# A change to a kernel

A Trainium2 kernel in raw Bass. Each change is traced through the code before it is run; then its result is given, and at the end why.

## The inputs

From the reference program:

~~~python
kernel_name = 'mk_audio_tower_d2_tok_audfeat1024_r4_0099a7'
~~~

The reference program's inputs, by name, type and shape:

~~~text
x: float32 [64, 256, 256]
L0_tok_conv_w: float32 [256, 256, 16]
L0_tok_conv_b: float32 [256]
L0_tok_proj_w: float32 [256, 768]
L0_tok_proj_b: float32 [256]
L0_tok_ln_g: float32 [256]
L0_tok_ln_b: float32 [256]
L0_tok_pos_table: float32 [4096, 256]
L0_attn_time_decay: float32 [256]
L0_attn_time_first: float32 [256]
L0_attn_time_mix_k: float32 [256]
L0_attn_time_mix_v: float32 [256]
L0_attn_time_mix_r: float32 [256]
L0_attn_Wk: float32 [256, 256]
L0_attn_Wv: float32 [256, 256]
L0_attn_Wr: float32 [256, 256]
L0_attn_Wo: float32 [256, 256]
L0_ffn_gate_w: float32 [256, 8]
L0_ffn_gate_b: float32 [8]
L0_ffn_expert_w: float32 [8, 256, 256]
L0_ffn_expert_b: float32 [8, 256]
L1_attn_w_ih_0: float32 [1024, 256]
L1_attn_w_hh_0: float32 [1024, 256]
L1_attn_b_0: float32 [1024]
L1_attn_w_ih_1: float32 [1024, 256]
L1_attn_w_hh_1: float32 [1024, 256]
L1_attn_b_1: float32 [1024]
L1_attn_proj_w: float32 [256, 256]
L1_attn_proj_b: float32 [256]
L1_attn_ln_g: float32 [256]
L1_attn_ln_b: float32 [256]
L1_ffn_w_gate: float32 [704, 256]
L1_ffn_w_up: float32 [704, 256]
L1_ffn_w_down: float32 [256, 704]
~~~

## The kernel

This version passes the check below. Parts that the changes do not touch are left out, as marked.

~~~python
from contextlib import ExitStack
import concourse.bass as bass
from concourse import mybir
F32 = mybir.dt.float32
I32 = mybir.dt.int32
ALU = mybir.AluOpType
ACT = mybir.ActivationFunctionType
AX_X = mybir.AxisListType.X
P = 128
SEQ, T, D = 64, 16, 256
BS = 16
ROWS = SEQ * T
TILES = ROWS // P
DC = D // P
CH = 4
CR = ROWS // CH
CT = CR // P
KQ = 4
G = 2
GR = ROWS // G
GT = GR // P
GS = SEQ // G
TP = T + 1
E = 8
INNER = 704
HALF = INNER // 2
IC = (INNER + P - 1) // P
GU = 2 * INNER // P
WP = T - 2
BLK = 16
WN = -(-(GU * D + DC * INNER) // (WP * BLK)) * BLK
EPS = 1e-5
RSQRT_SEED = float(0x5F3759DF)
STICKY = 1.0 - 2.0 ** -23
MAGIC = 2.0 ** 22
def program(nc, a, out):
    with ExitStack() as ctx:
        def sb(name, shape, dt=F32):
            return ctx.enter_context(nc.sbuf_tensor(name, shape, dt))
        def sem(name):
            return ctx.enter_context(nc.semaphore(name))
        arena = sb("arena", [P, 32768])
        xin = arena[:, 0:16384].rearrange("p (s k c r) -> p s k c r", s=2, k=BS, c=DC)
        convw = arena[:, 16384:24576].rearrange("p (k c o) -> p k c o", k=BS, c=DC)
        dev = arena[:, 24576:32768].rearrange("p (b k r) -> p b k r", b=4, k=BS)
        lstm_w = arena[:, 0:8192].rearrange("p (w c u m) -> p w c u m", w=4, c=DC, u=DC)
        w_ff = arena[:, 8192:8192 + WP * WN]
# ... lines 48 to 61 left out
        wgu_t = arena[:, 13472:16288].rearrange("p (c i) -> p c i", c=DC)
        xtp = sb("xtp", [P, DC, SEQ, TP])
        xt = arena[:, 28800:30848].rearrange("p (c r) -> p c r", c=DC)
# ... lines 65 to 75 left out
        xn = sb("xn", [P, TILES, D])
        ident = sb("ident", [P, P])
# ... lines 78 to 94 left out
        ff = arena[:, 21920:24736].rearrange("p (a i) -> p a i", a=4)
# ... lines 96 to 98 left out
        bsc = arena[:, 32384:32768].rearrange("p (a b) -> p a b", a=2)
        ps = ctx.enter_context(nc.psum_tensor("ps", [P, 8, 512], F32))
        yt = comb[:, :, :, :].rearrange("p a b c -> p (a b c)")[:, 0:2048].rearrange("p (c s t) -> p c s t", c=DC, s=SEQ)
        hqt = comb[:, :, :, :].rearrange("p a b c -> p (a b c)")[:, 2048:2048 + IC * P].rearrange("p (c r) -> p c r", c=IC)
        res = mean[:, :, :]
        xflat = xtp[:, :, :, :].rearrange("p c s t -> p (c s t)")
        xtp4 = xflat[:, 0:2048].rearrange("p (j d) -> p j d", j=TILES)
        x_in = [[sem(f"x_in{s}_{q}") for q in range(KQ)] for s in range(2)]
        convw_in = [sem(f"convw_in{q}") for q in range(KQ)]
        small_in = sem("small_in")
        attw_in = sem("attw_in")
        experts_in = sem("experts_in")
        ffw_in = sem("ffw_in")
# ... lines 112 to 128 left out
        offset_added = sem("offset_added")
# ... lines 130 to 161 left out
        hT_ready = [sem("h0T_ready"), sem("h1T_ready")]
        x_used = sem("x_used")
        wq_part = sem("wq_part")
        wq_diff = sem("wq_diff")
        wq_ready = sem("wq_ready")
        wq_turned = sem("wq_turned")
        wqt_ready = sem("wqt_ready")
        state_zero = sem("state_zero")
# ... lines 170 to 177 left out
        lp_ready = sem("lp_ready")
        lp_bias = sem("lp_bias")
        gelu_ready = sem("gelu_ready")
        xq_ready = sem("xq_ready")
        xqt_turned = sem("xqt_turned")
        xqt_ready = sem("xqt_ready")
        gu_ready = sem("gu_ready")
        silu_ready = sem("silu_ready")
        gu_used = sem("gu_used")
        hq_ready = sem("hq_ready")
        hqt_turned = sem("hqt_turned")
        hqt_ready = sem("hqt_ready")
        down_ready = sem("down_ready")
        res_ready = sem("res_ready")
        dve_chain = sem("dve_chain")
        pool_chain = sem("pool_chain")
        act_chain = sem("act_chain")
        def bc(ap, shape):
            return ap.to_broadcast(shape)
        block = ctx.enter_context(nc.Block())
        @block.sync
        def _(sp):
            def load_convw(q):
                sp.dma_start(convw[:, q * 4:q * 4 + 4], a["convw"][:, q * 4:q * 4 + 4]).then_inc(convw_in[q], 16)
            load_convw(0)
            for q in range(KQ):
                sp.dma_start(xin[:, 0, q * 4:q * 4 + 4], a["x"][0, q]).then_inc(x_in[0][q], 16)
            for q in range(1, KQ):
                load_convw(q)
            for q in range(KQ):
                sp.dma_start(xin[:, 1, q * 4:q * 4 + 4], a["x"][1, q]).then_inc(x_in[1][q], 16)
            sp.dma_start(attw[:], a["attw"]).then_inc(attw_in, 16)
            for c in range(2, CH):
                for q in range(KQ):
                    if q == 0:
                        sp.wait_ge(conv_ready, c - 1)
                        sp.wait_ge(max_ready, c - 1)
                        sp.wait_ge(dev_ready, 4 * (c - 1))
                    sp.dma_start(xin[:, c % 2, q * 4:q * 4 + 4], a["x"][c, q]).then_inc(x_in[c % 2][q], 16)
            sp.wait_ge(conv_ready, CH)
            sp.wait_ge(max_ready, CH)
            sp.wait_ge(dev_ready, 4 * CH)
            sp.wait_ge(ss_ready, 4 * CH)
            sp.dma_start(experts, a["experts"]).then_inc(experts_in, 16)
            sp.dma_start(w_gu, a["w_gu"]).then_inc(ffw_in, 16)
            sp.dma_start(w_dn, a["w_dn"]).then_inc(ffw_in, 16)
            sp.dma_start(lstm_w, a["lstm_w"]).then_inc(lstm_in, 16)
            sp.wait_ge(wo_ready, G)
            for l in range(2):
                for u in range(DC):
                    sp.dma_start(lbias[u * SEQ:(u + 1) * SEQ, l], a[f"l_b{l}"][u:u + 1].to_broadcast([SEQ, 4 * P])
                                 ).then_inc(lstm_bias_in, 16)
            for j in range(TILES):
                sp.wait_ge(res_ready, j + 1)
                sp.dma_start(out[j], res[:, j % 2, 0:D]).then_inc(out_done[j % 2], 16)
            for s in range(2):
                sp.wait_ge(out_done[s], 8 * TILES)
        @block.gpsimd
        def _(pool):
            count = [0]
            def link(ins):
                count[0] += 1
                ins.then_inc(pool_chain, 1)
                pool.wait_ge(pool_chain, count[0])
# ... lines 242 to 288 left out
            for n in range(GT * E):
# ... lines 290 to 293 left out
                pool.tensor_tensor(h[:, j], h[:, j], scaled[:, n % 6], ALU.add).then_inc(scaled_used, 1)
            def step_input(t, slot):
                for cc in range(DC):
                    ins = pool.tensor_copy(xstep[:, slot, cc], xt[:, cc, bass.ds(t * SEQ, SEQ)])
                ins.then_inc(xstep_ready, 1)
            def keep_state(t, slot):
                pool.wait_ge(hT_ready[1], t + 2)
                pool.tensor_copy(yt[:, :, :, bass.ds(t, 1)], hT[1][:, slot].unsqueeze(3)).then_inc(y_copied, 1)
            pool.wait_ge(xt3_ready, G)
            step_input(0, 0)
            step_input(1, 1)
            for j in range(TILES):
                ins = pool.tensor_tensor(h[:, j], h[:, j], rows[:, 5, :], ALU.add)
            ins.then_inc(offset_added, 1)
            with pool.Fori(1, T - 2, 2) as t:
                pool.wait_ge(x_used, t)
                step_input(t + 1, 0)
                keep_state(t - 1, 0)
                pool.wait_ge(x_used, t + 1)
                step_input(t + 2, 1)
                keep_state(t, 1)
            keep_state(T - 2, 0)
            keep_state(T - 1, 1)
        @block.scalar
        def _(act_e):
            e = act_e
            NS = [0]
            def small(dst, src):
                NS[0] += 1
                e.dma_start(dst, src).then_inc(small_in, 16)
            e.wait_ge(x_in[0][KQ - 1], 16)
            small(cols[:], a["cols"])
            small(projw[:], a["projw"])
# ... lines 327 to 406 left out
            def lstm_act(l, n):
                e.wait_ge(l_pre[l], n)
                G_, A_ = gat[:, l], act[:, l]
                e.activation(A_[:, 0:256], G_[:, 0:256], ACT.Exp).then_inc(l_act[l], 1)
                e.activation(A_[:, 256:384], G_[:, 256:384], ACT.Tanh).then_inc(l_act[l], 1)
                e.activation(A_[:, 384:512], G_[:, 384:512], ACT.Tanh, scale=0.5).then_inc(l_act[l], 1)
            def lstm_tanh(l, n):
                e.wait_ge(l_cell[l], n)
                e.activation(ltmp[:, l, 3, :], cst[:, l], ACT.Tanh).then_inc(l_tanh[l], 1)
            def keep_turned(l, n, slot):
                e.wait_ge(h_turned[l], n)
                if l == 1:
                    e.wait_ge(y_copied, n)
                e.activation(hT[l][:, slot].rearrange("p c b -> p (c b)"), ps[:, 4 + l, 0:P], ACT.Identity
                             ).then_inc(hT_ready[l], 1)
            def lstm_wave(w, slot):
                lstm_act(0, w + 1)
                lstm_tanh(0, w + 1)
                lstm_act(1, w)
                keep_turned(0, w + 1, slot)
                lstm_tanh(1, w)
            lstm_act(0, 1)
            lstm_tanh(0, 1)
# ... lines 430 to 445 left out
            for n in range(6):
# ... lines 447 to 454 left out
                else:
                    e.activation(wd_t[:, 4, :], ps[:, 6, 0:D], ACT.Identity).then_inc(wqt_ready, 1)
                    ins = e.activation(wd_t[0:64, 5, :], ps[0:64, 6, D:2 * D], ACT.Identity)
                ins.then_inc(wqt_ready, 1)
            for i in range(TILES // 2):
                e.wait_ge(xqt_turned, i + 1)
                e.activation(xt[:, :, 2 * i * P:(2 * i + 2) * P], ps[:, 4 + i].rearrange("p (c r) -> p c r", c=DC),
                             ACT.Identity).then_inc(xqt_ready, 1)
            for j in range(TILES):
                for hf in range(2):
                    n = 2 * j + hf
                    e.wait_ge(gu_ready, n + 1)
                    if n >= 1:
                        e.wait_ge(gu_used, n)
                    e.activation(ff[:, 3, hf * HALF:(hf + 1) * HALF], ps[:, 2 * (n % 2), 0:HALF],
                                 ACT.Silu).then_inc(silu_ready, 1)
                e.wait_ge(hqt_turned, j + 1)
                if j:
                    e.wait_ge(down_ready, j)
                e.activation(hqt[:, 0:4, :].rearrange("p a b -> p (a b)"), ps[:, 4], ACT.Identity).then_inc(hqt_ready, 1)
                e.activation(hqt[:, 4, :], ps[:, 5, 0:P], ACT.Identity).then_inc(hqt_ready, 1)
                e.activation(hqt[0:64, 5, :], ps[0:64, 5, P:2 * P], ACT.Identity).then_inc(hqt_ready, 1)
        @block.vector
        def _(e):
            count = [0]
            def link(ins):
                count[0] += 1
                ins.then_inc(dve_chain, 1)
                e.wait_ge(dve_chain, count[0])
            def stats(src, j0, n):
                for j in range(j0, j0 + n):
                    e.bn_stats(bst[:, j], src(j)).then_inc(dve_chain, 1)
                count[0] += n
                e.wait_ge(dve_chain, count[0])
                for j in range(j0, j0 + n):
                    e.bn_aggr(mv[:, j], bst[:, j]).then_inc(dve_chain, 1)
                count[0] += n
                e.wait_ge(dve_chain, count[0])
            def rsqrt(j0, n):
                v, y, t = rs[:, 0, j0:j0 + n], rs[:, 1, j0:j0 + n], rs[:, 2, j0:j0 + n]
                link(e.tensor_scalar(v, mv[:, j0:j0 + n, 1], EPS, None, ALU.add))
                link(e.tensor_scalar(t.bitcast(I32), v.bitcast(I32), 1, None, ALU.logical_shift_right))
                link(e.tensor_scalar(y.bitcast(I32), t.bitcast(I32), -1.0, RSQRT_SEED, ALU.mult, ALU.add))
                for _ in range(3):
                    link(e.tensor_tensor(t, y, y, ALU.mult))
                    link(e.scalar_tensor_tensor(t, t, -0.5, v, ALU.mult, ALU.mult))
                    link(e.scalar_tensor_tensor(y, t, 1.5, y, ALU.add, ALU.mult))
            def normalize(dst, src, j):
                return e.tensor_scalar(dst, src, mv[:, j, 0:1], rs[:, 1, j:j + 1], ALU.subtract, ALU.mult)
            def layernorm(dst, src, j0, n, done):
                stats(src, j0, n)
                rsqrt(j0, n)
                for j in range(j0, j0 + n):
                    normalize(dst(j), src(j), j).then_inc(done, 1)
            def links(ins, last):
                ins.then_inc(dve_chain, 1)
                count[0] += 1
                if last:
                    e.wait_ge(dve_chain, count[0])
# ... lines 514 to 533 left out
                layernorm(xj, hj, j0, GT, xn1_ready)
            def sums(c):
                for q in range(KQ):
                    e.wait_ge(x_in[c % 2][q], 16 * (c // 2 + 1))
                s = mean[:, c % 2]
                link(e.tensor_reduce(s, xin[:, c % 2].rearrange("p k c r -> p (c r) k"), AX_X, ALU.add))
                e.tensor_scalar(s, s, 1.0 / BS, None, ALU.mult).then_inc(mean_ready, 1)
            def maxima(c):
                if c >= 2:
                    e.wait_ge(proj_ready, c - 1)
                e.tensor_reduce(comb[:, c % 2, 4:6].rearrange("p c r -> p (c r)"),
                                xin[:, c % 2].rearrange("p k c r -> p (c r) k"), AX_X, ALU.max).then_inc(max_ready, 1)
            def square_sums(c):
                for u in range(4):
# ... lines 548 to 662 left out
                        e.wait_ge(expert_used[1], n + 1)
            def third_norm(g):
                layernorm(lambda j: xn[:, j], lambda j: h[:, j], GT * g, GT, xn3_ready)
            def fp4(x, n, tmp, s, ready):
                nb = n // BLK
                xb = x.rearrange("p (b k) -> p b k", k=BLK)
                tb = tmp.rearrange("p (b k) -> p b k", k=BLK)
                scale, inv = bsc[:, s, 0:nb], bsc[:, s, nb:2 * nb]
                link(e.tensor_reduce(scale, xb, AX_X, ALU.max, apply_absolute_value=True))
                link(e.tensor_scalar(scale, scale, 1.0 / 6.0, 1e-12, ALU.mult, ALU.max))
                link(e.reciprocal(inv, scale))
                link(e.tensor_scalar(inv, inv, STICKY, None, ALU.mult))
                link(e.tensor_tensor(xb, xb, bc(inv.unsqueeze(2), [P, nb, BLK]), ALU.mult))
                link(e.tensor_scalar(tmp.bitcast(I32), x.bitcast(I32), 0x7F800000, 0x00400000,
                                     ALU.bitwise_and, ALU.bitwise_or))
                link(e.tensor_scalar(tmp, tmp, 1.5, MAGIC, ALU.max, ALU.mult))
                link(e.tensor_tensor(x, x, tmp, ALU.add))
                link(e.tensor_tensor(x, x, tmp, ALU.subtract))
                e.tensor_tensor(xb, xb, bc(scale.unsqueeze(2), [P, nb, BLK]), ALU.mult).then_inc(ready, 1)
            mixes(0)
            weighted_values(0)
            scans(0)
# ... lines 685 to 701 left out
            def lstm_pre(l, n, bank):
                e.wait_ge(l_sum[l], n)
                e.tensor_tensor(gat[:, l], ps[:, bank], lbias[:, l], ALU.add).then_inc(l_pre[l], 1)
            def lstm_cell(l, n):
                ei, ef, tg, to = (act[:, l, 128 * i:128 * (i + 1)] for i in range(4))
                e.wait_ge(l_act[l], n * 3 - 2)
                e.tensor_tensor(ltmp[:, l, 0], ef, cst[:, l], ALU.mult).then_inc(cell_part[l], 1)
                e.wait_ge(l_act[l], n * 3 - 1)
                e.tensor_tensor(ltmp[:, l, 1], ei, tg, ALU.mult).then_inc(cell_part[l], 1)
                e.wait_ge(cell_part[l], n * 3 - 1)
                e.tensor_tensor(cst[:, l], ltmp[:, l, 0], ltmp[:, l, 1], ALU.add).then_inc(l_cell[l], 1)
                e.wait_ge(l_act[l], n * 3)
                e.tensor_scalar(ltmp[:, l, 2], act[:, l, 384:512], 0.5, 0.5, ALU.mult, ALU.add).then_inc(cell_part[l], 1)
                e.wait_ge(l_tanh[l], n)
                e.wait_ge(cell_part[l], n * 3)
                e.tensor_tensor(hrow[:, l], ltmp[:, l, 2], ltmp[:, l, 3], ALU.mult).then_inc(l_h[l], 1)
            wf_scale, wf_inv, wf_tmp = bsc[:, 0, 0:WN // BLK], bsc[:, 1, 0:WN // BLK], xflat[:, 0:WN]
            def weights_unit(p):
                xb = w_ff.rearrange("p (b k) -> p b k", k=BLK)[:, bass.ds(p * (WN // BLK), WN // BLK)]
                e.tensor_reduce(wf_scale, xb, AX_X, ALU.max, apply_absolute_value=True).then_inc(wq_part, 1)
                e.wait_ge(wq_part, p * 8 + 1)
                e.tensor_scalar(wf_scale, wf_scale, 1.0 / 6.0, 1e-12, ALU.mult, ALU.max).then_inc(wq_part, 1)
                e.wait_ge(wq_part, p * 8 + 2)
                e.reciprocal(wf_inv, wf_scale).then_inc(wq_part, 1)
                e.wait_ge(wq_part, p * 8 + 3)
                e.tensor_scalar(wf_inv, wf_inv, STICKY, None, ALU.mult).then_inc(wq_part, 1)
                e.wait_ge(wq_part, p * 8 + 4)
                e.tensor_tensor(xb, xb, bc(wf_inv.unsqueeze(2), [P, WN // BLK, BLK]), ALU.mult).then_inc(wq_part, 1)
            def weights_round(p):
                xb = w_ff.rearrange("p (b k) -> p b k", k=BLK)[:, bass.ds(p * (WN // BLK), WN // BLK)]
                x = w_ff[:, bass.ds(p * WN, WN)]
                e.wait_ge(wq_part, p * 8 + 5)
                e.tensor_scalar(wf_tmp.bitcast(I32), w_ff.bitcast(I32)[:, bass.ds(p * WN, WN)], 0x7F800000, 0x00400000,
                                ALU.bitwise_and, ALU.bitwise_or).then_inc(wq_part, 1)
                e.wait_ge(wq_part, p * 8 + 6)
                e.tensor_scalar(wf_tmp, wf_tmp, 1.5, MAGIC, ALU.max, ALU.mult).then_inc(wq_part, 1)
                e.wait_ge(wq_part, p * 8 + 7)
                e.tensor_tensor(x, x, wf_tmp, ALU.add).then_inc(wq_part, 1)
                e.wait_ge(wq_part, p * 8 + 8)
                e.tensor_tensor(x, x, wf_tmp, ALU.subtract).then_inc(wq_diff, 1)
                e.wait_ge(wq_diff, p + 1)
                e.tensor_tensor(xb, xb, bc(wf_scale.unsqueeze(2), [P, WN // BLK, BLK]), ALU.mult).then_inc(wq_ready, 1)
            e.wait_ge(ffw_in, 32)
            e.wait_ge(ffpad_made, 1)
            e.wait_ge(lstm_bias_in, 64)
            lstm_pre(0, 1, 0)
            lstm_cell(0, 1)
            with e.Fori(1, T - 2, 2) as t:
                for k in range(2):
                    lstm_pre(0, t + (k + 1), 1 - k)
                    lstm_cell(0, t + (k + 1))
                    weights_unit(t + (k - 1))
                    lstm_pre(1, t + k, 2 + k)
                    lstm_cell(1, t + k)
                    weights_round(t + (k - 1))
            lstm_pre(0, T, 1)
            lstm_cell(0, T)
            for n in (T - 1, T):
# ... lines 760 to 762 left out
                e.wait_ge(lp_ready, j // 2 + 1)
                e.tensor_tensor(xtp4[:, j], ps[:, j // 2, (j % 2) * D:(j % 2 + 1) * D], rows[:, 3, :],
                                ALU.add).then_inc(lp_bias, 1)
            e.wait_ge(offset_added, 1)
            for g in range(G):
                j0, xj = GT * g, (lambda j: xn[:, j])
                for j in range(j0, j0 + GT):
                    e.wait_ge(gelu_ready, j + 1)
                    links(e.tensor_tensor(xn[:, j], xn[:, j], xtp4[:, j], ALU.add), j == j0 + GT - 1)
                stats(xj, j0, GT)
                rsqrt(j0, GT)
                affine(xj, lambda j: xtp4[:, j], rows[:, 4, :], lambda j: h[:, j], lambda j: h[:, j], j0, GT)
                stats(lambda j: h[:, j], j0, GT)
                rsqrt(j0, GT)
                for j in range(j0, j0 + GT):
                    links(normalize(xn[:, j], h[:, j], j), j == j0 + GT - 1)
                fp4(xn[:, j0:j0 + GT].rearrange("p j d -> p (j d)"), GT * D,
                    xflat[:, j0 * D:(j0 + GT) * D], 0, xq_ready)
                e.wait_ge(xq_ready, g + 1)
            for j in range(TILES):
                for hf in range(2):
                    n = 2 * j + hf
                    e.wait_ge(silu_ready, n + 1)
                    if hf == 0 and j:
                        e.wait_ge(hqt_turned, j)
                    x = ff[:, 0, hf * HALF:(hf + 1) * HALF]
                    e.tensor_tensor(x, ff[:, 3, hf * HALF:(hf + 1) * HALF], ps[:, 2 * (n % 2) + 1, 0:HALF],
                                    ALU.mult).then_inc(gu_used, 1)
                    e.wait_ge(gu_used, n + 1)
                    fp4(x, HALF, ff[:, 1, 0:HALF], hf, hq_ready)
                    e.wait_ge(hq_ready, n + 1)
                e.wait_ge(down_ready, j + 1)
                if j >= 2:
                    e.wait_ge(out_done[j % 2], 16 * (j // 2))
                e.tensor_tensor(res[:, j % 2, 0:D], h[:, j], ps[:, 6 + j % 2, 0:D], ALU.add).then_inc(res_ready, 1)
        @block.tensor
        def _(e):
            def chain(dst, pairs):
                for i, (w, x) in enumerate(pairs):
                    ins = e.matmul(dst, w, x, start=(i == 0), stop=(i == len(pairs) - 1))
                return ins
# ... lines 804 to 822 left out
            for c in range(CH):
                if c >= 2:
                    e.wait_ge(conv_used, 2 * (c - 1))
                for k in range(BS):
                    if k % 4 == 0:
                        e.wait_ge(x_in[c % 2][k // 4], 16 * (c // 2 + 1))
                        if c == 0:
                            e.wait_ge(convw_in[k // 4], 16)
                    for cc in range(DC):
# ... lines 832 to 868 left out
            def turn_group(g, done):
                for cc in range(DC):
                    for i in range(GT):
                        ins = e.transpose(ps[:, 6 + cc, i * P:(i + 1) * P],
                                          xn[:, GT * g + i, cc * P:(cc + 1) * P], ident[:])
                ins.then_inc(done, 1)
# ... lines 875 to 924 left out
                turn_group(g, xt3_turned)
            e.wait_ge(lstm_in, 16)
            def turn_weights():
                e.wait_ge(wq_ready, WP)
                for n in range(3):
                    if n:
                        e.wait_ge(wqt_ready, n)
                    for cc in range(DC):
                        for i in range(min(4, GU - 4 * n)):
                            ins = e.transpose(ps[:, 4 + cc, i * P:(i + 1) * P], w_gu[:, 4 * n + i, cc * P:(cc + 1) * P], ident[:])
                    ins.then_inc(wq_turned, 1)
                e.wait_ge(wqt_ready, 3)
                for i in range(3):
                    for k in range(2):
                        ic = 2 * i + k
                        w = min(P, INNER - ic * P)
                        for c in range(DC):
                            ins = e.transpose(ps[0:w, 4 + i, k * D + c * P:k * D + (c + 1) * P],
                                              w_dn[:, c, ic * P:ic * P + w], ident[:])
                    ins.then_inc(wq_turned, 1)
# ... lines 945 to 950 left out
            def input_part(t, slot):
                e.wait_ge(xstep_ready, t + 1)
                products(slot, 0, xstep[:, slot], True, False).then_inc(x_used, 1)
            def recurrent0(t, slot):
                e.wait_ge(hT_ready[0], t + 1)
                products(slot, 1, hT[0][:, 1 - slot], False, True).then_inc(l_sum[0], 1)
            def layer1(t, slot):
                e.wait_ge(hT_ready[0], t + 2)
                products(2 + slot, 2, hT[0][:, slot], True, False)
                e.wait_ge(hT_ready[1], t + 1)
                products(2 + slot, 3, hT[1][:, 1 - slot], False, True).then_inc(l_sum[1], 1)
            def turn_state(l, n):
                e.wait_ge(l_h[l], n)
                e.transpose(ps[:, 4 + l, 0:P], hrow[:, l], ident[:]).then_inc(h_turned[l], 1)
            input_part(0, 0)
            recurrent0(0, 0)
            input_part(1, 1)
            turn_state(0, 1)
            recurrent0(1, 1)
            layer1(0, 0)
            input_part(2, 0)
            turn_state(0, 2)
            with e.Fori(2, T - 2, 2) as t:
                for k in range(2):
                    recurrent0(t + k, k)
                    turn_state(1, t + (k - 1))
                    layer1(t + (k - 1), 1 - k)
                    input_part(t + (k + 1), 1 - k)
                    turn_state(0, t + (k + 1))
            for t in (T - 2, T - 1):
                recurrent0(t, t % 2)
                turn_state(1, t - 1)
                layer1(t - 1, (t - 1) % 2)
                if t + 1 < T:
                    input_part(t + 1, (t + 1) % 2)
                turn_state(0, t + 1)
            turn_state(1, T - 1)
            layer1(T - 1, 1)
            turn_state(1, T)
# ... lines 990 to 994 left out
                if j % 2:
                    ins.then_inc(lp_ready, 1)
            turn_weights()
            e.wait_ge(wqt_ready, 7)
            for i in range(TILES // 2):
                e.wait_ge(xq_ready, i // 2 + 1)
                for cc in range(DC):
                    for k in range(2):
                        ins = e.transpose(ps[:, 4 + i, cc * D + k * P:cc * D + (k + 1) * P],
                                          xn[:, 2 * i + k, cc * P:(cc + 1) * P], ident[:])
                ins.then_inc(xqt_turned, 1)
            e.wait_ge(wqt_ready, 7)
            def gate_up(j):
                if j % 2 == 0:
                    e.wait_ge(xqt_ready, j // 2 + 1)
                for hf in range(2):
                    n = 2 * j + hf
                    if n >= 2:
                        e.wait_ge(gu_used, n - 1)
                    for k in range(2):
                        ins = chain(ps[:, 2 * (n % 2) + k, 0:HALF],
                                    [(xt[:, cc, j * P:(j + 1) * P],
                                      wgu_t[:, cc, k * INNER + hf * HALF:k * INNER + (hf + 1) * HALF])
                                     for cc in range(DC)])
                    ins.then_inc(gu_ready, 1)
            gate_up(0)
            for j in range(TILES):
                if j + 1 < TILES:
                    gate_up(j + 1)
                e.wait_ge(hq_ready, 2 * j + 2)
                if j == 0:
                    e.wait_ge(xqt_ready, TILES // 2)
                else:
                    e.wait_ge(hqt_ready, 3 * j)
                for ic in range(IC):
                    w = min(P, INNER - ic * P)
                    ins = e.transpose(ps[0:w, 4 + ic // 4, (ic % 4) * P:(ic % 4 + 1) * P],
                                      ff[:, 0, ic * P:ic * P + w], ident[:])
                ins.then_inc(hqt_turned, 1)
                e.wait_ge(hqt_ready, 3 * j + 3)
                if j >= 2:
                    e.wait_ge(res_ready, j - 1)
                pairs = [(hqt[0:min(P, INNER - ic * P), ic], wd_t[0:min(P, INNER - ic * P), ic]) for ic in range(IC)]
                chain(ps[:, 6 + j % 2, 0:D], pairs).then_inc(down_ready, 1)
NSMALL = 20
def kernel(**inputs):
    import numpy as np
# ... lines 1042 to 1044 left out
    def halves(w):
        return w.reshape(w.shape[0] // P, P, w.shape[1]).transpose(1, 0, 2)
# ... lines 1047 to 1080 left out
    aps = {k: nc.dram_tensor("in_" + k, v.shape, mybir.dt.from_np(v.dtype), kind="ExternalInput").ap() for k, v in arrays.items()}
    out = nc.dram_tensor("out", (TILES, P, D), F32, kind="ExternalOutput").ap()
# ... lines 1083 to 1086 left out
~~~

## The check

Each version is built for the chip and then run in the instruction-level simulator with its race detector on. The run must end, and the outputs must be finite and agree with the reference within bounds. A version can fail by a data race, a semaphore race, a deadlock, NaN or inf, wrong values, a read of memory that it has not written, or a refusal by the build. The simulator fills memory that was never written with NaN and refuses most reads of bytes that still belong to an earlier tile. The race detector takes semaphore waits and drains, with what follows from them, as order. Queue order serves between TensorE's matmuls and transposes, except in the row-tile case below; on another engine it does not order a compute instruction's write after an earlier compute instruction's read, whatever the distance. It also counts as data races, when nothing orders them, two engines on one PSUM bank and 32-partition quadrant, reads included; two matmuls from different row tiles of one tiling mode into one bank and quadrant; and two Pool instructions in which different Q7 cores both read or both write the same 16 partitions, the cores being counted from each operand's start partition. A wait on an engine's compute instruction covers its earlier compute instructions. Most reads of SBUF or PSUM bytes last written under another tensor's name are refused, padding included.

## Change 1, to the kernel above

~~~diff
--- before.py
+++ after.py
@@ -25,6 +25,7 @@
 INNER = 704
 HALF = INNER // 2
 IC = (INNER + P - 1) // P
+GB = -(-2 * INNER // 512)
 GU = 2 * INNER // P
 WP = T - 2
 BLK = 16
@@ -100,10 +101,15 @@
         ps = ctx.enter_context(nc.psum_tensor("ps", [P, 8, 512], F32))
         yt = comb[:, :, :, :].rearrange("p a b c -> p (a b c)")[:, 0:2048].rearrange("p (c s t) -> p c s t", c=DC, s=SEQ)
         hqt = comb[:, :, :, :].rearrange("p a b c -> p (a b c)")[:, 2048:2048 + IC * P].rearrange("p (c r) -> p c r", c=IC)
+        bscf = bsc[:, :, :].rearrange("p a b -> p (a b)")
+        wf_scale = [bsc[:, 0, 0:WN // BLK], bsc[:, 0, 64:64 + WN // BLK]]
+        wf_inv = bsc[:, 1, 0:WN // BLK]
         res = mean[:, :, :]
         xflat = xtp[:, :, :, :].rearrange("p c s t -> p (c s t)")
+        wf_tmp, wf_x = xflat[:, 0:WN], xflat[:, WN:2 * WN]
         xtp4 = xflat[:, 0:2048].rearrange("p (j d) -> p j d", j=TILES)
         x_in = [[sem(f"x_in{s}_{q}") for q in range(KQ)] for s in range(2)]
+        first_in = [sem("first_in0"), sem("first_in1")]
         convw_in = [sem(f"convw_in{q}") for q in range(KQ)]
         small_in = sem("small_in")
         attw_in = sem("attw_in")
@@ -162,8 +168,17 @@
         hT_ready = [sem("h0T_ready"), sem("h1T_ready")]
         x_used = sem("x_used")
         wq_part = sem("wq_part")
+        wq_inv = sem("wq_inv")
+        wq_unit = sem("wq_unit")
+        wq_bits = sem("wq_bits")
+        wq_magic = sem("wq_magic")
+        wq_sum = sem("wq_sum")
         wq_diff = sem("wq_diff")
-        wq_ready = sem("wq_ready")
+        skip_added = sem("skip_added")
+        xq_diff = sem("xq_diff")
+        hq_diff = sem("hq_diff")
+        wq_scaled = sem("wq_scaled")
+        wf_copied = sem("wf_copied")
         wq_turned = sem("wq_turned")
         wqt_ready = sem("wqt_ready")
         state_zero = sem("state_zero")
@@ -178,6 +193,7 @@
         lp_ready = sem("lp_ready")
         lp_bias = sem("lp_bias")
         gelu_ready = sem("gelu_ready")
+        xq0_ready = sem("xq0_ready")
         xq_ready = sem("xq_ready")
         xqt_turned = sem("xqt_turned")
         xqt_ready = sem("xqt_ready")
@@ -192,6 +208,8 @@
         dve_chain = sem("dve_chain")
         pool_chain = sem("pool_chain")
         act_chain = sem("act_chain")
+        def loads(c, q):
+            return c // 2 + 1 - (c % 2 == 0 and q == 0)
         def bc(ap, shape):
             return ap.to_broadcast(shape)
         block = ctx.enter_context(nc.Block())
@@ -199,11 +217,12 @@
         def _(sp):
             def load_convw(q):
                 sp.dma_start(convw[:, q * 4:q * 4 + 4], a["convw"][:, q * 4:q * 4 + 4]).then_inc(convw_in[q], 16)
-            load_convw(0)
-            for q in range(KQ):
-                sp.dma_start(xin[:, 0, q * 4:q * 4 + 4], a["x"][0, q]).then_inc(x_in[0][q], 16)
+            for k in (0, 2):
+                sp.dma_start(convw[:, k:k + 2], a["convw"][:, k:k + 2]).then_inc(first_in[k // 2], 16)
+                sp.dma_start(xin[:, 0, k:k + 2], a["x"][0, 0][:, k:k + 2]).then_inc(first_in[k // 2], 16)
             for q in range(1, KQ):
                 load_convw(q)
+                sp.dma_start(xin[:, 0, q * 4:q * 4 + 4], a["x"][0, q]).then_inc(x_in[0][q], 16)
             for q in range(KQ):
                 sp.dma_start(xin[:, 1, q * 4:q * 4 + 4], a["x"][1, q]).then_inc(x_in[1][q], 16)
             sp.dma_start(attw[:], a["attw"]).then_inc(attw_in, 16)
@@ -305,15 +324,45 @@
             for j in range(TILES):
                 ins = pool.tensor_tensor(h[:, j], h[:, j], rows[:, 5, :], ALU.add)
             ins.then_inc(offset_added, 1)
+            def weights_unit(p):
+                pool.wait_ge(ffw_in, 32)
+                pool.tensor_copy(wf_x, w_ff[:, bass.ds(p * WN, WN)]).then_inc(wf_copied, 1)
+                pool.wait_ge(wf_copied, 2 * p + 1)
+                pool.wait_ge(wq_inv, p + 1)
+                xb = wf_x.rearrange("p (b k) -> p b k", k=BLK)
+                pool.tensor_tensor(xb, xb, bc(wf_inv.unsqueeze(2), [P, WN // BLK, BLK]), ALU.mult).then_inc(wq_unit, 1)
+            def weights_round(p):
+                x, xb = wf_x, wf_x.rearrange("p (b k) -> p b k", k=BLK)
+                pool.wait_ge(wq_magic, p + 1)
+                pool.tensor_tensor(x, x, wf_tmp, ALU.add).then_inc(wq_sum, 1)
+                pool.wait_ge(wq_sum, p + 1)
+                pool.tensor_tensor(x, x, wf_tmp, ALU.subtract).then_inc(wq_diff, 1)
+                pool.wait_ge(wq_diff, p + 1)
+                pool.tensor_tensor(xb, xb, bc(wf_scale[1].unsqueeze(2), [P, WN // BLK, BLK]), ALU.mult).then_inc(wq_scaled, 1)
+                pool.wait_ge(ffw_in, 32)
+                pool.wait_ge(wq_scaled, p + 1)
+                pool.tensor_copy(w_ff[:, bass.ds(p * WN, WN)], wf_x).then_inc(wf_copied, 1)
             with pool.Fori(1, T - 2, 2) as t:
-                pool.wait_ge(x_used, t)
-                step_input(t + 1, 0)
-                keep_state(t - 1, 0)
-                pool.wait_ge(x_used, t + 1)
-                step_input(t + 2, 1)
-                keep_state(t, 1)
+                for k in range(2):
+                    pool.wait_ge(x_used, t + k)
+                    step_input(t + (k + 1), k)
+                    keep_state(t + (k - 1), k)
+                    weights_unit(t + (k - 1))
+                    weights_round(t + (k - 1))
             keep_state(T - 2, 0)
             keep_state(T - 1, 1)
+            for j in range(GT, TILES):
+                pool.wait_ge(gelu_ready, j + 1)
+                pool.tensor_tensor(xn[:, j], xn[:, j], xtp4[:, j], ALU.add).then_inc(skip_added, 1)
+            def times_scale(x, s, n, diff, count, ready):
+                pool.wait_ge(diff, count)
+                xb = x.rearrange("p (b k) -> p b k", k=BLK)
+                pool.tensor_tensor(xb, xb, bc(bscf[:, s:s + n // BLK].unsqueeze(2), [P, n // BLK, BLK]),
+                                   ALU.mult).then_inc(ready, 1)
+            for j in range(TILES):
+                if j == 2:
+                    times_scale(xn[:, GT:TILES].rearrange("p j d -> p (j d)"), 192, GT * D, xq_diff, 1, xq_ready)
+                times_scale(ff[:, j % 2], (j % 2) * 96, INNER, hq_diff, j + 1, hq_ready)
         @block.scalar
         def _(act_e):
             e = act_e
@@ -422,8 +471,8 @@
             def lstm_wave(w, slot):
                 lstm_act(0, w + 1)
                 lstm_tanh(0, w + 1)
+                keep_turned(0, w + 1, slot)
                 lstm_act(1, w)
-                keep_turned(0, w + 1, slot)
                 lstm_tanh(1, w)
             lstm_act(0, 1)
             lstm_tanh(0, 1)
@@ -456,24 +505,33 @@
                     e.activation(wd_t[:, 4, :], ps[:, 6, 0:D], ACT.Identity).then_inc(wqt_ready, 1)
                     ins = e.activation(wd_t[0:64, 5, :], ps[0:64, 6, D:2 * D], ACT.Identity)
                 ins.then_inc(wqt_ready, 1)
-            for i in range(TILES // 2):
+            def keep_xq(i):
                 e.wait_ge(xqt_turned, i + 1)
-                e.activation(xt[:, :, 2 * i * P:(2 * i + 2) * P], ps[:, 4 + i].rearrange("p (c r) -> p c r", c=DC),
+                e.activation(xt[:, :, 2 * i * P:(2 * i + 2) * P],
+                             ps[:, 7 if i == 1 else 6].rearrange("p (c r) -> p c r", c=DC),
                              ACT.Identity).then_inc(xqt_ready, 1)
+            def silu(j):
+                e.wait_ge(gu_ready, j + 1)
+                if j >= 1:
+                    e.wait_ge(gu_used, j)
+                e.activation(ff[:, 3], ps[:, GB * (j % 2):GB * (j % 2 + 1)].rearrange("p a b -> p (a b)")[:, 0:INNER],
+                             ACT.Silu).then_inc(silu_ready, 1)
+            keep_xq(0)
+            keep_xq(1)
+            silu(0)
+            silu(1)
             for j in range(TILES):
-                for hf in range(2):
-                    n = 2 * j + hf
-                    e.wait_ge(gu_ready, n + 1)
-                    if n >= 1:
-                        e.wait_ge(gu_used, n)
-                    e.activation(ff[:, 3, hf * HALF:(hf + 1) * HALF], ps[:, 2 * (n % 2), 0:HALF],
-                                 ACT.Silu).then_inc(silu_ready, 1)
                 e.wait_ge(hqt_turned, j + 1)
                 if j:
                     e.wait_ge(down_ready, j)
-                e.activation(hqt[:, 0:4, :].rearrange("p a b -> p (a b)"), ps[:, 4], ACT.Identity).then_inc(hqt_ready, 1)
-                e.activation(hqt[:, 4, :], ps[:, 5, 0:P], ACT.Identity).then_inc(hqt_ready, 1)
-                e.activation(hqt[0:64, 5, :], ps[0:64, 5, P:2 * P], ACT.Identity).then_inc(hqt_ready, 1)
+                e.activation(hqt[:, 0:4, :].rearrange("p a b -> p (a b)"), ps[:, 6], ACT.Identity).then_inc(hqt_ready, 1)
+                e.activation(hqt[:, 4, :], ps[:, 7, 0:P], ACT.Identity).then_inc(hqt_ready, 1)
+                e.activation(hqt[0:64, 5, :], ps[0:64, 7, P:2 * P], ACT.Identity).then_inc(hqt_ready, 1)
+                if j == 2:
+                    keep_xq(2)
+                    keep_xq(3)
+                if j + 2 < TILES:
+                    silu(j + 2)
         @block.vector
         def _(e):
             count = [0]
@@ -534,7 +592,11 @@
                 layernorm(xj, hj, j0, GT, xn1_ready)
             def sums(c):
                 for q in range(KQ):
-                    e.wait_ge(x_in[c % 2][q], 16 * (c // 2 + 1))
+                    if c == 0 and q == 0:
+                        e.wait_ge(first_in[0], 32)
+                        e.wait_ge(first_in[1], 32)
+                    else:
+                        e.wait_ge(x_in[c % 2][q], 16 * loads(c, q))
                 s = mean[:, c % 2]
                 link(e.tensor_reduce(s, xin[:, c % 2].rearrange("p k c r -> p (c r) k"), AX_X, ALU.add))
                 e.tensor_scalar(s, s, 1.0 / BS, None, ALU.mult).then_inc(mean_ready, 1)
@@ -663,11 +725,11 @@
                         e.wait_ge(expert_used[1], n + 1)
             def third_norm(g):
                 layernorm(lambda j: xn[:, j], lambda j: h[:, j], GT * g, GT, xn3_ready)
-            def fp4(x, n, tmp, s, ready):
+            def fp4(x, n, tmp, s, diff, between=None):
                 nb = n // BLK
                 xb = x.rearrange("p (b k) -> p b k", k=BLK)
                 tb = tmp.rearrange("p (b k) -> p b k", k=BLK)
-                scale, inv = bsc[:, s, 0:nb], bsc[:, s, nb:2 * nb]
+                scale, inv = bscf[:, s:s + nb], bscf[:, s + nb:s + 2 * nb]
                 link(e.tensor_reduce(scale, xb, AX_X, ALU.max, apply_absolute_value=True))
                 link(e.tensor_scalar(scale, scale, 1.0 / 6.0, 1e-12, ALU.mult, ALU.max))
                 link(e.reciprocal(inv, scale))
@@ -677,8 +739,9 @@
                                      ALU.bitwise_and, ALU.bitwise_or))
                 link(e.tensor_scalar(tmp, tmp, 1.5, MAGIC, ALU.max, ALU.mult))
                 link(e.tensor_tensor(x, x, tmp, ALU.add))
-                link(e.tensor_tensor(x, x, tmp, ALU.subtract))
-                e.tensor_tensor(xb, xb, bc(scale.unsqueeze(2), [P, nb, BLK]), ALU.mult).then_inc(ready, 1)
+                if between:
+                    between()
+                e.tensor_tensor(x, x, tmp, ALU.subtract).then_inc(diff, 1)
             mixes(0)
             weighted_values(0)
             scans(0)
@@ -715,32 +778,23 @@
                 e.wait_ge(l_tanh[l], n)
                 e.wait_ge(cell_part[l], n * 3)
                 e.tensor_tensor(hrow[:, l], ltmp[:, l, 2], ltmp[:, l, 3], ALU.mult).then_inc(l_h[l], 1)
-            wf_scale, wf_inv, wf_tmp = bsc[:, 0, 0:WN // BLK], bsc[:, 1, 0:WN // BLK], xflat[:, 0:WN]
-            def weights_unit(p):
+            def weights_scale(p, first=False):
                 xb = w_ff.rearrange("p (b k) -> p b k", k=BLK)[:, bass.ds(p * (WN // BLK), WN // BLK)]
-                e.tensor_reduce(wf_scale, xb, AX_X, ALU.max, apply_absolute_value=True).then_inc(wq_part, 1)
-                e.wait_ge(wq_part, p * 8 + 1)
-                e.tensor_scalar(wf_scale, wf_scale, 1.0 / 6.0, 1e-12, ALU.mult, ALU.max).then_inc(wq_part, 1)
-                e.wait_ge(wq_part, p * 8 + 2)
-                e.reciprocal(wf_inv, wf_scale).then_inc(wq_part, 1)
-                e.wait_ge(wq_part, p * 8 + 3)
-                e.tensor_scalar(wf_inv, wf_inv, STICKY, None, ALU.mult).then_inc(wq_part, 1)
-                e.wait_ge(wq_part, p * 8 + 4)
-                e.tensor_tensor(xb, xb, bc(wf_inv.unsqueeze(2), [P, WN // BLK, BLK]), ALU.mult).then_inc(wq_part, 1)
-            def weights_round(p):
-                xb = w_ff.rearrange("p (b k) -> p b k", k=BLK)[:, bass.ds(p * (WN // BLK), WN // BLK)]
-                x = w_ff[:, bass.ds(p * WN, WN)]
-                e.wait_ge(wq_part, p * 8 + 5)
-                e.tensor_scalar(wf_tmp.bitcast(I32), w_ff.bitcast(I32)[:, bass.ds(p * WN, WN)], 0x7F800000, 0x00400000,
-                                ALU.bitwise_and, ALU.bitwise_or).then_inc(wq_part, 1)
-                e.wait_ge(wq_part, p * 8 + 6)
-                e.tensor_scalar(wf_tmp, wf_tmp, 1.5, MAGIC, ALU.max, ALU.mult).then_inc(wq_part, 1)
-                e.wait_ge(wq_part, p * 8 + 7)
-                e.tensor_tensor(x, x, wf_tmp, ALU.add).then_inc(wq_part, 1)
-                e.wait_ge(wq_part, p * 8 + 8)
-                e.tensor_tensor(x, x, wf_tmp, ALU.subtract).then_inc(wq_diff, 1)
-                e.wait_ge(wq_diff, p + 1)
-                e.tensor_tensor(xb, xb, bc(wf_scale.unsqueeze(2), [P, WN // BLK, BLK]), ALU.mult).then_inc(wq_ready, 1)
+                e.tensor_reduce(wf_scale[0], xb, AX_X, ALU.max, apply_absolute_value=True).then_inc(wq_part, 1)
+                e.wait_ge(wq_part, p * 3 + 1)
+                if not first:
+                    e.wait_ge(wq_scaled, p)
+                e.tensor_scalar(wf_scale[1], wf_scale[0], 1.0 / 6.0, 1e-12, ALU.mult, ALU.max).then_inc(wq_part, 1)
+                e.wait_ge(wq_part, p * 3 + 2)
+                e.reciprocal(wf_inv, wf_scale[1]).then_inc(wq_part, 1)
+                e.wait_ge(wq_part, p * 3 + 3)
+                e.tensor_scalar(wf_inv, wf_inv, STICKY, None, ALU.mult).then_inc(wq_inv, 1)
+            def weights_steps(p):
+                e.wait_ge(wq_unit, p + 1)
+                e.tensor_scalar(wf_tmp.bitcast(I32), wf_x.bitcast(I32), 0x7F800000, 0x00400000,
+                                ALU.bitwise_and, ALU.bitwise_or).then_inc(wq_bits, 1)
+                e.wait_ge(wq_bits, p + 1)
+                e.tensor_scalar(wf_tmp, wf_tmp, 1.5, MAGIC, ALU.max, ALU.mult).then_inc(wq_magic, 1)
             e.wait_ge(ffw_in, 32)
             e.wait_ge(ffpad_made, 1)
             e.wait_ge(lstm_bias_in, 64)
@@ -750,10 +804,10 @@
                 for k in range(2):
                     lstm_pre(0, t + (k + 1), 1 - k)
                     lstm_cell(0, t + (k + 1))
-                    weights_unit(t + (k - 1))
+                    weights_scale(t + (k - 1))
                     lstm_pre(1, t + k, 2 + k)
                     lstm_cell(1, t + k)
-                    weights_round(t + (k - 1))
+                    weights_steps(t + (k - 1))
             lstm_pre(0, T, 1)
             lstm_cell(0, T)
             for n in (T - 1, T):
@@ -763,38 +817,59 @@
                 e.wait_ge(lp_ready, j // 2 + 1)
                 e.tensor_tensor(xtp4[:, j], ps[:, j // 2, (j % 2) * D:(j % 2 + 1) * D], rows[:, 3, :],
                                 ALU.add).then_inc(lp_bias, 1)
-            e.wait_ge(offset_added, 1)
-            for g in range(G):
+            def lstm_norm(g):
                 j0, xj = GT * g, (lambda j: xn[:, j])
-                for j in range(j0, j0 + GT):
-                    e.wait_ge(gelu_ready, j + 1)
-                    links(e.tensor_tensor(xn[:, j], xn[:, j], xtp4[:, j], ALU.add), j == j0 + GT - 1)
+                if g == 0:
+                    e.wait_ge(offset_added, 1)
+                    for j in range(j0, j0 + GT):
+                        e.wait_ge(gelu_ready, j + 1)
+                        links(e.tensor_tensor(xn[:, j], xn[:, j], xtp4[:, j], ALU.add), j == j0 + GT - 1)
+                else:
+                    e.wait_ge(skip_added, GT)
                 stats(xj, j0, GT)
                 rsqrt(j0, GT)
                 affine(xj, lambda j: xtp4[:, j], rows[:, 4, :], lambda j: h[:, j], lambda j: h[:, j], j0, GT)
+            def last_norm(g):
+                j0 = GT * g
                 stats(lambda j: h[:, j], j0, GT)
                 rsqrt(j0, GT)
                 for j in range(j0, j0 + GT):
                     links(normalize(xn[:, j], h[:, j], j), j == j0 + GT - 1)
+            def quantise(g):
+                j0 = GT * g
                 fp4(xn[:, j0:j0 + GT].rearrange("p j d -> p (j d)"), GT * D,
-                    xflat[:, j0 * D:(j0 + GT) * D], 0, xq_ready)
-                e.wait_ge(xq_ready, g + 1)
-            for j in range(TILES):
-                for hf in range(2):
-                    n = 2 * j + hf
-                    e.wait_ge(silu_ready, n + 1)
-                    if hf == 0 and j:
-                        e.wait_ge(hqt_turned, j)
-                    x = ff[:, 0, hf * HALF:(hf + 1) * HALF]
-                    e.tensor_tensor(x, ff[:, 3, hf * HALF:(hf + 1) * HALF], ps[:, 2 * (n % 2) + 1, 0:HALF],
-                                    ALU.mult).then_inc(gu_used, 1)
-                    e.wait_ge(gu_used, n + 1)
-                    fp4(x, HALF, ff[:, 1, 0:HALF], hf, hq_ready)
-                    e.wait_ge(hq_ready, n + 1)
+                    xflat[:, j0 * D:(j0 + GT) * D], 192, xq_diff if g else dve_chain)
+            def residual(j):
                 e.wait_ge(down_ready, j + 1)
                 if j >= 2:
                     e.wait_ge(out_done[j % 2], 16 * (j // 2))
-                e.tensor_tensor(res[:, j % 2, 0:D], h[:, j], ps[:, 6 + j % 2, 0:D], ALU.add).then_inc(res_ready, 1)
+                e.tensor_tensor(res[:, j % 2, 0:D], h[:, j], ps[:, 7, D:2 * D], ALU.add).then_inc(res_ready, 1)
+            def inner(j):
+                e.wait_ge(silu_ready, j + 1)
+                if j >= 2:
+                    e.wait_ge(hqt_turned, j - 1)
+                x = ff[:, j % 2]
+                e.tensor_tensor(x, ff[:, 3], ps[:, GB * (j % 2):GB * (j % 2 + 1)].rearrange("p a b -> p (a b)")[:, INNER:2 * INNER],
+                                ALU.mult).then_inc(gu_used, 1)
+                e.wait_ge(gu_used, j + 1)
+                fp4(x, INNER, ff[:, 2], (j % 2) * 96, hq_diff, between=(lambda: residual(j - 1)) if j else None)
+            lstm_norm(0)
+            last_norm(0)
+            quantise(0)
+            count[0] += 1
+            e.wait_ge(dve_chain, count[0])
+            xb = xn[:, 0:GT].rearrange("p j (b k) -> p (j b) k", k=BLK)
+            e.tensor_tensor(xb, xb, bc(bscf[:, 192:192 + GT * D // BLK].unsqueeze(2), [P, GT * D // BLK, BLK]),
+                            ALU.mult).then_inc(xq0_ready, 1)
+            e.wait_ge(xq0_ready, 1)
+            lstm_norm(1)
+            inner(0)
+            last_norm(1)
+            inner(1)
+            quantise(1)
+            for j in range(2, TILES):
+                inner(j)
+            residual(TILES - 1)
         @block.tensor
         def _(e):
             def chain(dst, pairs):
@@ -824,8 +899,10 @@
                 if c >= 2:
                     e.wait_ge(conv_used, 2 * (c - 1))
                 for k in range(BS):
-                    if k % 4 == 0:
-                        e.wait_ge(x_in[c % 2][k // 4], 16 * (c // 2 + 1))
+                    if c == 0 and k in (0, 2):
+                        e.wait_ge(first_in[k // 2], 32)
+                    elif k % 4 == 0:
+                        e.wait_ge(x_in[c % 2][k // 4], 16 * loads(c, k // 4))
                         if c == 0:
                             e.wait_ge(convw_in[k // 4], 16)
                     for cc in range(DC):
@@ -925,7 +1002,7 @@
                 turn_group(g, xt3_turned)
             e.wait_ge(lstm_in, 16)
             def turn_weights():
-                e.wait_ge(wq_ready, WP)
+                e.wait_ge(wf_copied, 2 * WP)
                 for n in range(3):
                     if n:
                         e.wait_ge(wqt_ready, n)
@@ -968,22 +1045,22 @@
             turn_state(0, 1)
             recurrent0(1, 1)
             layer1(0, 0)
+            turn_state(0, 2)
             input_part(2, 0)
-            turn_state(0, 2)
             with e.Fori(2, T - 2, 2) as t:
                 for k in range(2):
                     recurrent0(t + k, k)
                     turn_state(1, t + (k - 1))
                     layer1(t + (k - 1), 1 - k)
+                    turn_state(0, t + (k + 1))
                     input_part(t + (k + 1), 1 - k)
-                    turn_state(0, t + (k + 1))
             for t in (T - 2, T - 1):
                 recurrent0(t, t % 2)
                 turn_state(1, t - 1)
                 layer1(t - 1, (t - 1) % 2)
+                turn_state(0, t + 1)
                 if t + 1 < T:
                     input_part(t + 1, (t + 1) % 2)
-                turn_state(0, t + 1)
             turn_state(1, T - 1)
             layer1(T - 1, 1)
             turn_state(1, T)
@@ -995,47 +1072,55 @@
                 if j % 2:
                     ins.then_inc(lp_ready, 1)
             turn_weights()
-            e.wait_ge(wqt_ready, 7)
-            for i in range(TILES // 2):
-                e.wait_ge(xq_ready, i // 2 + 1)
+            def turn_xq(i):
+                if i < 2:
+                    e.wait_ge(xq0_ready, 1)
+                else:
+                    e.wait_ge(xq_ready, 1)
+                    e.wait_ge(xqt_ready, i)
                 for cc in range(DC):
                     for k in range(2):
-                        ins = e.transpose(ps[:, 4 + i, cc * D + k * P:cc * D + (k + 1) * P],
+                        ins = e.transpose(ps[:, 7 if i == 1 else 6, cc * D + k * P:cc * D + (k + 1) * P],
                                           xn[:, 2 * i + k, cc * P:(cc + 1) * P], ident[:])
                 ins.then_inc(xqt_turned, 1)
-            e.wait_ge(wqt_ready, 7)
             def gate_up(j):
                 if j % 2 == 0:
                     e.wait_ge(xqt_ready, j // 2 + 1)
-                for hf in range(2):
-                    n = 2 * j + hf
-                    if n >= 2:
-                        e.wait_ge(gu_used, n - 1)
-                    for k in range(2):
-                        ins = chain(ps[:, 2 * (n % 2) + k, 0:HALF],
-                                    [(xt[:, cc, j * P:(j + 1) * P],
-                                      wgu_t[:, cc, k * INNER + hf * HALF:k * INNER + (hf + 1) * HALF])
-                                     for cc in range(DC)])
-                    ins.then_inc(gu_ready, 1)
+                if j >= 2:
+                    e.wait_ge(gu_used, j - 1)
+                for b in range(GB):
+                    n = min(512, 2 * INNER - 512 * b)
+                    ins = chain(ps[:, GB * (j % 2) + b, 0:n],
+                                [(xt[:, cc, j * P:(j + 1) * P], wgu_t[:, cc, 512 * b:512 * b + n]) for cc in range(DC)])
+                ins.then_inc(gu_ready, 1)
+            e.wait_ge(wqt_ready, 7)
+            turn_xq(0)
+            turn_xq(1)
             gate_up(0)
+            gate_up(1)
             for j in range(TILES):
-                if j + 1 < TILES:
-                    gate_up(j + 1)
-                e.wait_ge(hq_ready, 2 * j + 2)
+                e.wait_ge(hq_ready, j + 1)
                 if j == 0:
-                    e.wait_ge(xqt_ready, TILES // 2)
+                    e.wait_ge(xqt_ready, 2)
                 else:
                     e.wait_ge(hqt_ready, 3 * j)
+                    if j == 3:
+                        e.wait_ge(xqt_ready, TILES // 2)
                 for ic in range(IC):
                     w = min(P, INNER - ic * P)
-                    ins = e.transpose(ps[0:w, 4 + ic // 4, (ic % 4) * P:(ic % 4 + 1) * P],
-                                      ff[:, 0, ic * P:ic * P + w], ident[:])
+                    if ic == 4 and j:
+                        e.wait_ge(res_ready, j)
+                    ins = e.transpose(ps[0:w, 6 + ic // 4, (ic % 4) * P:(ic % 4 + 1) * P],
+                                      ff[:, j % 2, ic * P:ic * P + w], ident[:])
                 ins.then_inc(hqt_turned, 1)
                 e.wait_ge(hqt_ready, 3 * j + 3)
-                if j >= 2:
-                    e.wait_ge(res_ready, j - 1)
                 pairs = [(hqt[0:min(P, INNER - ic * P), ic], wd_t[0:min(P, INNER - ic * P), ic]) for ic in range(IC)]
-                chain(ps[:, 6 + j % 2, 0:D], pairs).then_inc(down_ready, 1)
+                chain(ps[:, 7, D:2 * D], pairs).then_inc(down_ready, 1)
+                if j == 2:
+                    turn_xq(2)
+                    turn_xq(3)
+                if j + 2 < TILES:
+                    gate_up(j + 2)
 NSMALL = 20
 def kernel(**inputs):
     import numpy as np
~~~

### Trace

1. Inventory, in diff order.
- GB = -(-1408 // 512) = 3.
- New views: bscf over bsc (384 columns), wf_scale[0] at 0:19, wf_scale[1] at 64:83, wf_inv at 192:211, wf_tmp at xflat 0:304, wf_x at xflat 304:608 (WN = 304).
- New semaphores: first_in[0..1], wq_inv/unit/bits/magic/sum/scaled, wf_copied, skip_added, xq_diff, hq_diff, xq0_ready. wq_ready goes.
- SP: the first quarter of convw and x is split into halves. loads() corrects the x_in[0][0] counts.
- Pool: weights_unit and weights_round in the LSTM loop, then skip adds for j = 4..7, then times_scale.
- ACT: keep_turned(0) moves ahead of lstm_act(1). keep_xq and silu use banks 6/7 and 0-5.
- Vector: weights_scale, weights_steps, reordered tail, residual inside fp4.
- PE: turn_state(0) moves ahead of input_part. turn_weights waits wf_copied 28. gate_up uses banks 0-2/3-5, turned tiles banks 6/7, down ps[:,7,256:512].

2. First loads. Each first_in gets 16 from convw and 16 from x, and readers wait for the full 32, so partial DMA counts cannot mislead. PE at c=0 waits at k=0 and k=2, then x_in and convw_in at k=4, 8, 12. x_in[0][0] is first incremented by chunk 2, and loads(2,0)=1 gives 16; loads(2,1)=2 gives 32. ACT waits x_in[0][3] ≥ 16, still produced. square_sums and deviations are partly left out; vector sums wait both halves first.

3. Weight units: can Vector overwrite what Pool reads? `e.wait_ge(wq_scaled, p)` precedes the writes of wf_scale[1] and wf_inv. For p=0 it is free; for p=1 it needs Pool's first scaling; for p=13 it needs thirteen. wq_part rises 3 per p, matching p*3+1..3. wf_tmp(p+1) is written after wq_unit p+2, later than Pool's reads of wf_tmp(p). Closed.

4. Does Pool's copy into wf_x race with the previous copy out? The copy out of p reads wf_x; the copy in of p+1 writes it, same engine, and queue order does not order a write after an earlier read. The Trainium skill also says that consecutive Pool instructions are no barrier between cores. No wait on wf_copied 2p+2 stands before it.
At Pool iteration m=p+2, step_input(m+1) raises xstep_ready to m+2, after the copy out. PE's input_part(m+1) waits for that, and turn_state(1,m) follows it on PE. ACT's keep_turned(1,m) waits h_turned[1], then raises hT_ready[1] to m+1. Pool's keep_state(m-1) waits exactly m+1 before the copy in.
For m=2: input_part(3) at PE t=2,k=0, turn_state(1,2) at k=1. For m=14: input_part(15) in the tail's t=14, turn_state(1,14) in t=15. The loop through three engines closes it.

5. Data for Pool's copies. Pool waits ffw_in 32. The pad lies in p=13 (3952..4256); Pool's round 12 waited on wq_magic 13, whose Vector side waited ffpad_made. The copy out of slice p follows Vector's reduction through wq_magic. PE's wf_copied 28 is 14 times 2. Every Pool operand is SBUF.

6. LSTM deadlock? Vector iteration m ends waiting wq_unit m. Pool gives it after hT_ready[1] ≥ m+1, which needs cell(1,m), already issued, PE's recurrent0(m+1) and turn_state(1,m). These need h0 state m+1, from cell(0,m+1), also issued. PE's input_part(m+1) needs step_input(m+1), issued by Pool earlier in the same iteration. ACT's keep_turned(0,w+1) needs turn_state(0,w+1), which precedes input_part and depends on layer1(w-1) only. keep_turned(1) calls are partly outside the printed lines, but lstm_wave itself is printed and state w-1 must precede lstm_act(1,w). No cycle.

7. Moved turns: the hT[0] slot overwritten by state w+1 was last read by recurrent0(w-1) and layer1(w-2), both before that turn on PE, so h_turned covers them. input_part now comes later, and its bank was consumed before hT_ready permitted recurrent0. The change only lengthens the gap.

8. xtp4 over wf_x: Vector writes 256:512 and 512:768 after lp_ready. The projection's wait is in left-out lines; it needs all of yt, whose last columns Pool writes after the weight loop, so that order covers the last copy out. Pool's skip adds wait gelu_ready; Vector's affine over xtp4[4:8] waits skip_added 4.

9. fp4 tail, bscf: inner uses 0:88 and 96:184; quantise uses 192:320, under 384. All disjoint. quantise(0) increments dve_chain and count follows by one. The unlinked subtract reads tmp, and the next inner writes tmp only after a linked reduction whose wait covers it. inner(j≥2) waits hqt_turned j-1, so ff[:, j%2] and its scale have been used by Pool and PE: for j=2, turn 0; for j=7, turn 5. ff[:,2] lies inside the declared ff.

10. Gate banks. Matmul widths are 512, 512, 384, one bank each. silu(j) waits gu_ready j+1 and gu_used j; inner waits silu_ready j+1; gate_up(j) waits gu_used j-1. ACT and Vector therefore take the shared middle bank in turn. One PSUM input in each Vector operation. Does gate_up(0) meet older readers of banks 0-5? wqt_ready 7 and xqt_ready 1 come after them.

11. Banks 6 and 7. turn_xq(0)/(1) use 6/7; turns 2 and 3 both use 6, with xqt_ready 2 then 3 between. At j=0 the transposes wait xqt_ready 2; at j=3, 4. ic=4 enters bank 7 after res_ready j, so residual(j-1) has read it. Down starts after hqt_ready 3j+3, so ACT has left bank 7; its start flag clears bits, not the data beside it. hqt is rewritten only after down_ready j.

12. Tail deadlock? inner(1) holds residual(0), which needs down(0): Pool hq_ready 1, ACT evacuation after silu(1), which needs gu_used 1 and gu_ready 2. All available. Pool's j=2 waits xq_diff, and quantise(1) precedes inner(2). At j=2 PE turns 2 and 3 match ACT's keep_xq(2)/(3), then gate_up(4) and silu(4). At j=7, res_ready 7 comes inside inner(7) before its hq_diff, and residual(7) follows. It runs out cleanly.

13. Values: scaling, sticky factor, rounding and final product are the same operations in the same order; Pool fp32 elementwise does those that moved to it. The semaphore growth is 12 net; the full list is partly left out.

14. Weighing: no fault found. The riskiest new access is Pool's copy into wf_x; it closes by `pool.wait_ge(hT_ready[1], t + 2)` through xstep_ready. Forecast: it should pass, with residual doubt on left-out lines.

Verdict before the run: it passes the check (chance of passing: 84 in 100).

### Result

The version passed the check.

## Why change 1 passed

A near version failed with a data race:

~~~text
PsumBankConflict: PSUM bank conflict (core 0): PE WRITE(ps) and the earlier Activation READ(ps) both use PSUM bank 6, partitions 0-31, and nothing orders them: the earlier instruction is Activation instruction #301 and engine PE is only synchronized with Activation instructions through #300.
Prior Instruction I-834 : ACT Activation wait:S[xqt_turned]>=4 out=[dt.float32@arena_set+29568:[[32768, 128], [1024, 2], [1, 256]]] in=[dt.float32@ps_set+3072:[[4096, 128], [1, 512]], 0, 1, 0] func=ActivationFunctionType.Identity  update:S[xqt_ready]++1
[cut]
~~~

From that version to this one:

~~~diff
--- before.py
+++ after.py
@@ -1105,4 +1105,6 @@
                 else:
                     e.wait_ge(hqt_ready, 3 * j)
+                    if j == 3:
+                        e.wait_ge(xqt_ready, TILES // 2)
                 for ic in range(IC):
                     w = min(P, INNER - ic * P)
~~~

Bank 6 is the tightest reuse. It carries the hq transposes of every `j` and also `turn_xq(2)` and `turn_xq(3)`. At `j == 2` ACT does its three hqt evacuations, taking `hqt_ready` to 9, and only then runs `keep_xq(2)` and `keep_xq(3)`. At `j == 3` PE's `e.wait_ge(hqt_ready, 3 * j)` asks for 9, so it covers neither. `turn_xq(3)` waits `xqt_ready` 3, and so does `gate_up(4)`, which covers `keep_xq(2)` alone. `hq_ready` 4 does not help: `inner(3)` needs `silu(3)`, which ACT issues at the end of `j == 1`. `e.wait_ge(xqt_ready, TILES // 2)`, value 4, supplies the missing order.

The near version lacks just that wait and the `if j == 3:` above it. Its message fits exactly: the earlier read waits `xqt_turned` 4, reads `ps_set+3072` (6 × 512, bank 6) and writes `arena_set+29568` (28800 + 768), which is `keep_xq(3)`. PE was synchronized only through Activation #300, this read being #301. The PE write is likely the first transpose of `j == 3`; the message does not name it.

The deciding rule, one PSUM bank and quadrant for one engine at a time, comes from the check and the message. The Trainium skill's PSUM page says the chip raises an error for such a collision and does not stall; that was not run here.

The trace in hindsight. The forecast was right. Step 11 holds the deciding fact in passing: "with xqt_ready 2 then 3 between" for the turns, and the wait for 4 at j=3. It does not show that `hqt_ready` 9, `hq_ready` 4 and `gate_up(4)` all leave `keep_xq(3)` uncovered, and step 14 names the `wf_x` copy as riskiest instead.

Step 6 is false where `turn_state(0,w+1)` "depends on layer1(w-1) only": `turn_state` also waits `l_h[0]` ≥ w+1, after `recurrent0(w)`. The absence of a cycle still holds.

Step 8 rests on left-out projection and GELU lines, and does not say what orders Vector's `xtp4` writes before Pool's reads. Steps 2, 6, 10 and 13 also lean on left-out lines. The pass settles these for the check.

To carry over. When two kinds of tile take turns in one PSUM bank, find the last reader of the bank before each write and check that the awaited count includes that reader; a count raised by the same engine just before it does not.
